# A change to a kernel

A Trainium2 kernel in raw Bass. Each change is traced through the code before it is run; then its result is given, and at the end why.

## The kernel

This version passes the check below. Parts that the changes do not touch are left out, as marked.

~~~python
from contextlib import ExitStack
import concourse.bass as bass
from concourse import mybir
P = 128
F32 = mybir.dt.float32
BF16 = mybir.dt.bfloat16
I32 = mybir.dt.int32
ALU = mybir.AluOpType
ACT = mybir.ActivationFunctionType
X = mybir.AxisListType.X
BIG = 1.0e30
NO_NODE = 8191.0
# ... lines 13 to 15 left out
def graph_layers(nc, x, xT, src, dst, etype, w0, w1, W, WT, attn_src, attn_dst, out):
    N, D = x.shape
    E = src.shape[0]
    R = W.shape[0]
    H, HD = attn_src.shape
    DC = D // P
    NT = -(-N // P) + 1
    NT += NT % 2
    NP_ = NT * P
    ET = -(-E // P)
    TAIL = E - (ET - 1) * P
    B = P // H
    NB = -(-(ET + NT - 2) // B)
    STEPS = B * NB
    BLK = -(-STEPS // P)
    KP = BLK * P
    FULL = (ET - 1) // P
    REST = (ET - 1) - FULL * P
    RH = R * H
    AW = D + H
    KW = 2 * P + 2
    SLOTS = B + 1
    assert D == H * HD and B * H == P
    BK = NT // 2
    SPAN = 2 * P
    KR = BLK * P
    FULLR = E // KR
    PP = 4
    TB = PP * BLK
    NBT = -(-(-(-E // KR)) // PP)
    HC = P // 2
# ... lines 47 to 53 stand in the diff
    def dram(name, shape, dt):
# ... lines 55 to 61 stand in the diff
    feat_d = dram("feat_d", [3, KP * P], BF16)
    last_d = dram("last_d", [1 + KP], F32)
    first_d = dram("first_d", [KP + 1], F32)
    whole_d = dram("whole_d", [2, KP], F32)
    level_d = dram("level_d", [KP // B, 2 * H * SLOTS], F32)
    with ExitStack() as ctx:
        def sb(name, shape, dt):
            return ctx.enter_context(nc.sbuf_tensor(name, shape, dt))
        def sem(name):
            return ctx.enter_context(nc.semaphore(name))
        nodes = sb("nodes", [P, NT * AW], F32)
        RW = 25600
        region = sb("region", [P, RW], F32)
        ZW = 4864 + NT * RH
        edge_z = sb("edge_z", [P, ZW], F32)
        type_t = sb("type_t", [P, KP], F32)
        local_t = sb("local_t", [P, KP], F32)
        idx_t = sb("idx_t", [P, KP], I32)
        ident = sb("ident", [P, P], F32)
        iota_row = sb("iota_row", [P, P], F32)
        iota_n = sb("iota_n", [P, SPAN], F32)
        nfeat = sb("nfeat", [P, P], BF16)
        pick = sb("pick", [P, H * SLOTS], F32)
        ones = sb("ones", [P, 1], F32)
        part = sb("part", [P, 1], F32)
        minus_half = sb("minus_half", [P, 2], F32)
# ... lines 88 to 93 stand in the diff
            n = 1
            for s in shape:
                n *= s
            v = base[:, at:at + n]
            names = "abcd"[:len(shape)]
            if len(shape) > 1:
                v = v.rearrange(f"p ({' '.join(names)}) -> p {' '.join(names)}",
                                **{k: s for k, s in zip(names, shape)})
            return v
        GA = 13312
        src_i = view(region, 0, KR).bitcast(I32)
        dst_i = view(region, KR, KR).bitcast(I32)
        loc_i = view(region, 2 * KR, KR).bitcast(I32)
        bt = view(region, 3 * KR, KR)
        v_row = view(region, 4 * KR, KR)
        q_row = view(region, 5 * KR, KR)
        count = [view(region, (6 + n) * KR, KR) for n in range(2)]
        place = [view(region, (8 + n) * KR, KR) for n in range(3)]
# ... lines 112 to 115 left out
        cnt, cols_f, cols_to, col_at, col_128, new_f, wins_to, base, start = [view(region, o + BK * n, BK) for n in range(9)]; o += 9 * BK
        cols_i = view(region, o, BK).bitcast(I32); o += BK
        ends_i = view(region, o, 2, BK).bitcast(I32); o += 2 * BK
        ends_f = view(region, o, 2, BK); o += 2 * BK
        wd = view(region, o, 2, BK); o += 2 * BK
        col_of = view(region, o, BLK, BK); o += BLK * BK
        assert o <= GA and P // PP == 8 * PP
        it_i = view(region, 8 * KR, KR).bitcast(I32)
        S_c = [view(region, COLS * n, COLS) for n in range(2)]
        halves = [view(region, 2 * KR + 2 * HC * n, 2, HC) for n in range(2)]
        q_i = view(region, 9 * KR, KR).bitcast(I32)
        w_f = view(region, 10 * KR, KR)
        masks = [view(region, GA + KR // 2 * t, KR // 2).bitcast(BF16) for t in range(BK)]
        iota_c = view(region, RW - COLS, COLS)
# ... lines 130 to 155 stand in the diff
        step_f = view(region, o, BLK, 4 * P); o += BLK * 4 * P
        firsts = view(region, o, KP); o += KP
        cmp = view(region, o, KP); o += KP
        step_local = view(region, o, BLK, P); o += BLK * P
        assert o <= GA
        o = 0
        dm = view(region, o, BLK, P + 1); o += BLK * (P + 1)
        valid = view(region, o, BLK, P); o += BLK * P
        kl_rows = view(region, o, BLK, KW); o += BLK * KW
# ... lines 165 to 230 left out
        fore = view(edge_z, o, H, SLOTS); o += H * SLOTS
        back = view(edge_z, o, H * SLOTS + 1); o += H * SLOTS + 1
        picked = [view(edge_z, o + H * SLOTS * n, H * SLOTS) for n in range(2)]; o += 2 * H * SLOTS
        hm = view(edge_z, o, 1); o += 1
        inits = view(edge_z, o, 2); o += 2
        top = view(edge_z, o, H); o += H
        drop = view(edge_z, o, H); o += H
        factor = view(edge_z, o, H); o += H
        fm = view(edge_z, o, H); o += H
        x1_back = [view(edge_z, o + 2 * D * h, 2, D) for h in range(2)]; o += 4 * D
        assert o <= 4864
        o = 0
# ... lines 243 to 267 stand in the diff
        feat_in = [sem(f"feat_in{h}") for h in range(2)]
        kl_in = [sem(f"kl_in{h}") for h in range(2)]
        links_in = [sem(f"links_in{h}") for h in range(2)]
        x1_in = [sem(f"x1_in{h}") for h in range(2)]
        stored = [sem(f"stored{h}") for h in range(2)]
        h_stored = [sem(f"h_stored{h}") for h in range(2)]
        gath = [[sem(f"gath{s}{q}") for q in range(4)] for s in range(4)]
        block = ctx.enter_context(nc.Block())
        ds = bass.ds
        ITN = NT // 2
        assert NT % 2 == 0
        SU = {}
        PS = {"wab": 1, "counts": 2, "v": 3, "wide": 3, "q": 8, "bucket": 9}
        IN = {"wab": 1, "v": 3, "wide": 7, "q": 9, "w_f": 10, "bucket": 12, "cells": 12}
        def in_pairs(eng, first, end, body):
            with eng.Fori(0, (end - first) // 2) as i:
                for n in range(first, first + 2):
                    body(2 * i + n, n % 2, i + n // 2)
            if (end - first) % 2:
                body(end - 1, (end - 1) % 2, (end - 1) // 2)
        def read_tiles(eng, row, at, n):
            regs = [eng.alloc_register(f"tile{k}_{nc.next_id()}") for k in range(n)]
            eng.load(regs, row[0:1, ds(at, n)])
            return [eng.snap(r, min_val=0, max_val=NT - 1) for r in regs]
# ... lines 292 to 298 stand in the diff
            for i in range(-1, NB + 1):
                body(i, i % 4, i // 4)
        def on_scalar(k):
            return k % 4 == 0
        def window_ready(eng, k):
            if on_scalar(k):
                eng.wait_ge(win_a, k // 4 + 1)
            else:
                eng.wait_ge(win_v, k - k // 4)
# ... lines 308 to 310 left out
        def _(v):
            n = [0]
            def do(ins):
                n[0] += 1
                ins.then_inc(setup, 1)
                v.wait_ge(setup, n[0])
            v.memset(src_i, NT * P).then_inc(pads_set, 1)
            v.memset(dst_i, 0).then_inc(pads_set, 1)
            v.memset(minus_half[:, :], -0.5).then_inc(pads_set, 1)
            v.wait_ge(iotas, 2)
# ... lines 321 to 350 left out
            v.tensor_copy(bt, loc_i).then_inc(bt_made, 1)
            v.wait_ge(bt_made, 1)
            for t in range(MASKED):
                v.tensor_scalar(masks[t], bt, float(t), 0.0, ALU.is_equal, ALU.add,
                                accum_out=cnt[:, t:t + 1]).then_inc(masked, 1)
# ... lines 356 to 358 left out
            v.scalar_tensor_tensor(out=v_row, in0=v_row, scalar=1.0, in1=count[0], op0=ALU.add,
                                   op1=ALU.mult).then_inc(v_made, 1)
            v.wait_ge(v_made, 1)
            v.wait_ge(sort_ps, PS["counts"])
# ... lines 363 to 368 left out
            do(v.tensor_tensor(col_at, cols_to, cols_f, ALU.subtract))
            do(v.tensor_scalar(col_128, col_at, float(P), None, ALU.mult))
            do(v.tensor_tensor(ends_i[:, 0, :], first_p, col_128, ALU.add))
            do(v.scalar_tensor_tensor(out=ends_i[:, 1, :], in0=past_p, scalar=float(HC - 1), in1=col_128,
                                      op0=ALU.add, op1=ALU.add))
            do(v.tensor_scalar(ends_i, ends_i, 6, None, ALU.logical_shift_right))
            do(v.tensor_copy(ends_f, ends_i))
            do(v.tensor_tensor(new_f, ends_f[:, 1, :], ends_f[:, 0, :], ALU.subtract))
            do(v.tensor_tensor_scan(wins_to, each, new_f, 0.0, ALU.mult, ALU.add))
            do(v.tensor_tensor(wd[:, 0, :], wins_to, new_f, ALU.subtract))
            do(v.tensor_tensor(base, ends_f[:, 0, :], wd[:, 0, :], ALU.subtract))
# ... lines 380 to 386 stand in the diff
            def put(t):
                v.wait_ge(scans, t + 1)
                if t >= 3:
# ... lines 390 to 403 stand in the diff
            do(v.tensor_reduce(goes_f, jumps, X, ALU.add))
            do(v.tensor_scalar(goes_i, goes_f, part[:, 0:1], None, ALU.add))
            do(v.tensor_scalar(col_i, goes_i, 1, None, ALU.logical_shift_right))
            do(v.tensor_scalar(odd_i, goes_i, 1, None, ALU.bitwise_and))
            do(v.tensor_copy(goes_col, col_i))
            SU["goes"] = n[0]
            do(v.tensor_copy(sides[:, 1, :], odd_i))
            do(v.tensor_scalar(sides[:, 0, :], sides[:, 1, :], -1.0, 1.0, ALU.mult, ALU.add))
            v.wait_ge(sort_in, IN["q"])
            v.tensor_scalar(w_i, q_i, 6, None, ALU.logical_shift_right).then_inc(wp_made, 1)
            v.tensor_scalar(p_i, q_i, HC - 1, None, ALU.bitwise_and).then_inc(wp_made, 1)
            v.wait_ge(wp_made, 2)
            v.wait_ge(sort_in, IN["v"])
# ... lines 417 to 422 stand in the diff
            def windows_of(k):
                if k >= 4:
                    v.wait_ge(moved, k - 3)
                v.tensor_tensor(win[k % 4], iota_row[:, 0:WW].unsqueeze(1).to_broadcast([P, TB, WW]),
                                w_i[:, TB * k:TB * k + TB].unsqueeze(2).to_broadcast([P, TB, WW]),
                                ALU.is_equal).then_inc(win_v, 1)
            def halves_of(k):
                v.wait_ge(moved, k + 1)
                if k >= 2:
                    v.wait_ge(o_ps, k - 1)
                v.tensor_tensor(halves[k % 2][0:WW, :, :], ps[0:WW, 2 + k % 2, 0:HC].unsqueeze(1).to_broadcast([WW, 2, HC]),
                                sides[0:WW, :, k].unsqueeze(2).to_broadcast([WW, 2, HC]), ALU.mult).then_inc(halves_made, 1)
# ... lines 435 to 447 left out
            for h in range(2):
                v.wait_ge(sort_in, IN["cells"] + h + 1)
                v.tensor_scalar(y_idx[:, h * OH:(h + 1) * OH], cells_i[:, h * OH:(h + 1) * OH], 9, None,
                                ALU.logical_shift_right).then_inc(y_ready, 1)
# ... lines 452 to 547 left out
            def whole_steps():
                v.wait_ge(firsts_io, 16 * 3)
                do(v.tensor_tensor(kl_rows[:, :, P + 1], kl_rows[:, :, KW - 1], kl_rows[:, :, P], ALU.mult))
                SU["kl"] = n[0]
            def link_rows():
                NBX = KP // B
                v.wait_ge(links_io, 16 * 4)
                v.memset(links_x, 0.0).then_inc(links_made, 1)
                v.wait_ge(links_made, 1)
                v.tensor_copy(links_x[0:NBX, 0, :, 1:SLOTS],
                              links_c[0:NBX, 0, :].unsqueeze(1).to_broadcast([NBX, H, B])).then_inc(links_made, 1)
                v.tensor_copy(links_x[0:NBX, 1, :, 0:B],
# ... lines 560 to 566 stand in the diff
                    v.wait_ge(segs0, k + 1)
                    if k:
                        v.wait_ge(added0, k)
                    into = sums0[:, ds(bucket[u] * (2 * D), 2 * D)]
                    v.tensor_tensor(into, ps[:, u, :], into, ALU.add).then_inc(added0, 1)
            for g in range(NG):
                if g % 4 == 0:
                    some = min(16, COLS - 4 * g)
                    v.load(bucket_regs[0:some], bucket_row[0:1, 4 * g:4 * g + some])
                    bucket = [v.snap(r, min_val=0, max_val=BK - 1) for r in bucket_regs[0:some]]
# ... lines 577 to 667 left out
            def add_sums(b, q, tile):
                for u in range(4):
                    at = B * b + 4 * q + u
# ... lines 671 to 784 left out
            def residual_sums(it, par, turns):
# ... lines 786 to 803 left out
                for h in range(2):
                    v.wait_ge(stats_made, 2 * (ITN + it) + h + 1)
                    v.sem_inc(stats_seen, 1)
                    v.bn_aggr(moments[par][:, h, :], stats[h][:, :]).then_inc(aggr_made, 1)
                v.wait_ge(aggr_made, 2 * (ITN + it) + 2)
                v.tensor_scalar(veps[par][:, :], moments[par][:, :, 1], LN_EPS, None, ALU.add).then_inc(veps_made, 1)
# ... lines 810 to 813 left out
        def _(sp):
            sp.wait_ge(pads_set, 2)
            for a, arr in ((src_i, src), (dst_i, dst)):
                sp.dma_start(a[0:FULLR, :], arr[0:FULLR * KR].rearrange("(p e) -> p e", e=KR)).then_inc(edges_in, 16)
                sp.dma_start(a[FULLR:FULLR + 1, 0:E - FULLR * KR],
                             arr[FULLR * KR:E].rearrange("(p e) -> p e", p=1)).then_inc(edges_in, 16)
            for a, att in enumerate((attn_src, attn_dst)):
                sp.dma_start(acol[:, a, :], att.rearrange("h d -> (h d)").rearrange("(c p) -> p c", p=P),
                             allow_slow_non_contiguous=True).then_inc(acol_in, 16)
            sp.dma_start(w_nat, W.rearrange("r (c p) f -> p r c f", p=P)).then_inc(w_in, 16)
            for a, w in enumerate((w1, w0)):
                sp.dma_start(w01[:, :, a * D:(a + 1) * D], w.rearrange("(c p) n -> p c n", p=P)).then_inc(w_in, 16)
            def load_chunk(it):
                if it >= 2:
                    sp.wait_ge(y_ps, 2 * (it - 1))
                some = min(2 * P, N - 2 * it * P)
                sp.dma_start(x_t[it % 2][:, :, 0:some], xT[:, 2 * it * P:2 * it * P + some]
                             .rearrange("(c p) n -> p c n", p=P)).then_inc(xt_in[it % 2], 16)
            load_chunk(0)
            load_chunk(1)
# ... lines 834 to 842 stand in the diff
                             arr[0:FULL * P * P].rearrange("(b p e) -> p b e", p=P, e=P)).then_inc(edges_in, 16)
                sp.dma_start(rows_i[0:REST, a, FULL, :],
                             arr[FULL * P * P:(ET - 1) * P].rearrange("(p e) -> p e", e=P)).then_inc(edges_in, 16)
                sp.dma_start(rows_i[REST:REST + 1, a, FULL, 0:TAIL],
                             arr[(ET - 1) * P:E].rearrange("(p e) -> p e", p=1)).then_inc(edges_in, 16)
            sp.wait_ge(setup, SU["rows"])
            sp.dma_start(edge_rows_d.rearrange("(b p) n -> p b n", p=P), rows_f).then_inc(rows_stored, 16)
            sp.wait_ge(setup, SU["tiles"])
            sp.dma_start(step_tile_d.rearrange("(b p) -> p b", p=P), j_i[:, 0:BLK],
                         allow_slow_non_contiguous=True).then_inc(steps_stored, 16)
            sp.wait_ge(steps_stored, 16)
            sp.dma_start(tile_row[:, :], step_tile_d.rearrange("(a k) -> a k", a=1)).then_inc(steps_stored, 16)
            sp.wait_ge(setup, SU["lasts"])
            sp.dma_start(last_d[0:1].rearrange("(a n) -> a n", a=1), dm[0:1, 0, 0:1]).then_inc(lasts_io, 16)
            sp.dma_start(last_d[1:1 + KP].rearrange("(b p) -> p b", p=P), dm[:, :, P],
                         allow_slow_non_contiguous=True).then_inc(lasts_io, 16)
            sp.wait_ge(lasts_io, 32)
            sp.dma_start(dm[:, :, 0], last_d[0:KP].rearrange("(b p) -> p b", p=P),
                         allow_slow_non_contiguous=True).then_inc(lasts_io, 16)
            sp.wait_ge(setup, SU["feats"])
            for a in range(3):
                sp.dma_start(feat_d[a, :].rearrange("(b p e) -> p b e", p=P, e=P), feats[a]).then_inc(feat_kept, 16)
            sp.wait_ge(setup, SU["firsts_kept"])
            sp.dma_start(first_d[KP:KP + 1].rearrange("(a n) -> a n", a=1), dm[0:1, 0, 0:1]).then_inc(firsts_io, 16)
            sp.dma_start(first_d[0:KP].rearrange("(b p) -> p b", p=P), kl_rows[:, :, 0],
                         allow_slow_non_contiguous=True).then_inc(firsts_io, 16)
            sp.wait_ge(firsts_io, 32)
# ... lines 870 to 911 left out
            def load_steps(b, par):
                sp.wait_ge(st_ps, 4 * b + 4)
                sp.dma_start(feat[par][0:3, :], feat_d[:, ds(B * P * b, B * P)]).then_inc(feat_in[par], 16)
                sp.wait_ge(peaked, b + 1)
# ... lines 916 to 919 left out
            def load_x1(it, par):
                sp.wait_ge(sum_made, it + 1)
                sp.dma_start(x1_back[par], x1_d[ds(2 * it * P, 2 * P), :]
                             .rearrange("(t p) n -> p t n", p=P)).then_inc(x1_in[par], 16)
            def store_out(it):
                for h in range(2):
                    sp.wait_ge(fin_made, 2 * it + h + 5)
# ... lines 927 to 931 left out
                store_out(it - 2)
            in_pairs(sp, 2, ITN, last_pair)
            store_out(ITN - 2)
            sp.wait_ge(fin_made, NT - 2 + 5)
            sp.dma_start(out[(NT - 2) * P:N, :], fin[0][0:N - (NT - 2) * P, :]).then_inc(stored[0], 16)
            sp.wait_ge(stored[0], 16 * ((NT - 2) // 2 + 2))
            sp.wait_ge(stored[1], 16 * ((NT - 2) // 2 + 1))
        @block.gpsimd
        def _(g):
# ... lines 941 to 951 stand in the diff
                g.tensor_tensor(at[k % 3], at[k % 3], v_col[:, TB * k:TB * k + TB].unsqueeze(2).to_broadcast([P, TB, HC]),
                                ALU.mult).then_inc(at_filled, 1)
            node_bound = g.snap(g.to_reg(NP_ - 1))
            row_bound = g.snap(g.to_reg(NP_ * R - 1))
            def gather_columns(c):
                if c >= RING:
                    g.wait_ge(segs0, 4 * (c - RING) + 4)
                g.sem_inc(pool_turns, 1)
                for u in range(4):
# ... lines 961 to 967 stand in the diff
                for b in range(BLK):
                    g.indirect_dma_start(step_f[:, b, :], None, edge_rows_d,
                                         bass.IndirectOffsetOnAxis(ap=i_i[:, b:b + 1], axis=0),
                                         bounds_check=KP - 1, oob_is_err=True).then_inc(step_rows, 16)
            for h in range(2):
                g.wait_ge(y_stored[h], 16 * ((ITN + 1 - h) // 2))
            g.wait_ge(y_ready, 1)
            for c in range(NG):
                if 4 * c <= OH < 4 * c + 4:
                    g.wait_ge(y_ready, 2)
# ... lines 978 to 980 left out
            def inverse_deviation(it, par):
                g.wait_ge(veps_made, it + 1)
                g.tensor_tensor(rstd[par][:, :], veps[par][:, :], minus_half[:, :], ALU.pow).then_inc(rstd_made, 1)
            in_pairs(g, 0, ITN, lambda it, par, turns: inverse_deviation(it, par))
            for h in range(2):
                g.wait_ge(h_stored[h], 16 * (ITN + 1))
            ha_rows = ha_d.rearrange("n (r w) -> (n r) w", w=AW)
            def gather(b, s):
                for q in range(4):
                    g.wait_ge(segs, B * b + 4 * q + 4)
                    g.sem_inc(pool_turns, 1)
                    for u in range(4):
                        k = 4 * q + u
                        g.indirect_dma_start(rows[s][:, k, :], None, ha_rows,
                                             bass.IndirectOffsetOnAxis(ap=idx_t[:, B * b + k:B * b + k + 1], axis=0),
                                             bounds_check=row_bound, oob_is_err=True).then_inc(gath[s][q], 16)
# ... lines 997 to 999 left out
            def finish(it, par, turns):
                g.wait_ge(veps_made, ITN + it + 1)
                g.tensor_tensor(rstd[par][:, :], veps[par][:, :], minus_half[:, :], ALU.pow).then_inc(rstd_made, 1)
            in_pairs(g, 0, ITN, finish)
        @block.scalar
        def _(a):
            a.wait_ge(setup, SU["iotas"])
            a.wait_ge(bt_made, 1)
            for t in range(MASKED, BK):
                k = t - MASKED
                if k >= 2:
                    a.wait_ge(counted, k - 1)
                a.activation(place[1 + k % 2], bt, ACT.Abs, bias=iota_row[:, t:t + 1], scale=-1.0).then_inc(s_near, 1)
                a.wait_ge(s_near, k + 1)
                a.activation(masks[t], place[1 + k % 2], ACT.Relu, bias=ones[:, 0:1], scale=-1.0,
                             accum_out=cnt[:, t:t + 1]).then_inc(counted, 1)
            a.wait_ge(sort_ps, PS["wab"])
            wps = ps[:, 6, 0:DC * 2 * RH].rearrange("p (c r a h) -> p c r a h", c=DC, r=R, a=2)
            for c in range(DC):
                a.copy(wab[:, c, 0:RH].rearrange("p (r h) -> p r h", r=R), wps[:, c, :, 0, :])
                last = a.copy(wab[:, c, RH:2 * RH].rearrange("p (h r) -> p r h", r=R), wps[:, c, :, 1, :])
            last.then_inc(sort_in, 1)
            def by_blocks(row):
                return row.rearrange("p (t b) -> p b t", b=BLK)
            a.wait_ge(sort_ps, PS["v"])
            for n, blocks in enumerate((slice(0, 4), slice(4, BLK))):
                a.copy(by_blocks(v_col)[:, blocks, :],
                       ps[:, 2 + n, 0:(blocks.stop - blocks.start) * P].rearrange("p (b t) -> p b t", t=P)).then_inc(sort_in, 1)
            for n in range(4):
# ... lines 1029 to 1043 stand in the diff
                       ps[:, 6 + n, 0:(blocks.stop - blocks.start) * P].rearrange("p (b t) -> p b t", t=P)).then_inc(sort_in, 1)
            a.wait_ge(wp_made, 2)
            a.copy(w_f, w_i).then_inc(sort_in, 1)
            a.wait_ge(sort_in, IN["w_f"])
            def windows_of(k):
                if k >= 4:
                    a.wait_ge(moved, k - 3)
                to = win[k % 4]
                for j in range(TB):
                    last = a.activation(to[:, j, :], iota_row[:, 0:WW], ACT.Abs, bias=w_f[:, TB * k + j:TB * k + j + 1],
                                        scale=-1.0)
                last.then_inc(s_near, 1)
                a.wait_ge(s_near, BK - MASKED + k // 4 + 1 + max(k - 2, 0))
                a.activation(to, to, ACT.Relu, bias=ones[:, 0:1], scale=-1.0).then_inc(win_a, 1)
            def columns_of(k):
                if k >= 2:
                    a.wait_ge(o_ps, k - 1)
                a.activation(S_c[k % 2], iota_c, ACT.Abs, bias=goes_col[:, k:k + 1], scale=-1.0).then_inc(s_near, 1)
                a.wait_ge(s_near, BK - MASKED + k + 1 + (k + 6) // 4)
                a.activation(S_c[k % 2], S_c[k % 2], ACT.Relu, bias=ones[:, 0:1], scale=-1.0).then_inc(s_made, 1)
            a.wait_ge(setup, SU["goes"])
            windows_of(0)
            for k in range(NBT):
# ... lines 1067 to 1069 left out
                if k == 2:
                    a.wait_ge(sort_ps, PS["bucket"])
# ... lines 1072 to 1187 left out
        def _(t):
            t.wait_ge(setup, SU["blk"])
            t.wait_ge(w_in, 48)
            for fc in range(DC):
                for r in range(R):
                    for c in range(DC):
                        mm = t.matmul(ps[:, 6, fc * 2 * RH + r * 2 * H:fc * 2 * RH + (r + 1) * 2 * H],
                                      lhsT=w_nat[:, r, c, fc * P:(fc + 1) * P], rhs=blk[:, c, :],
                                      start=(c == 0), stop=(c == DC - 1))
            mm.then_inc(sort_ps, 1)
            t.wait_ge(masked, MASKED)
            t.wait_ge(counted, BK - MASKED)
            for n, lhsT in enumerate((earlier, batch_first, batch_past, ones[:, 0:1].to_broadcast([P, P]))):
                mm = t.matmul(ps[:, 7, BK * n:BK * n + BK], lhsT=lhsT, rhs=cnt, start=True, stop=True)
            mm.then_inc(sort_ps, 1)
            def turn_rows(row, bank):
                for b in range(BLK):
                    mm = t.transpose(ps[:, bank + b // 4, (b % 4) * P:(b % 4) * P + P], row[:, b * P:b * P + P], ident[:, :])
                return mm
            t.wait_ge(v_made, 1)
            turn_rows(v_row, 2).then_inc(sort_ps, 1)
            t.wait_ge(setup, SU["wd"])
            t.wait_ge(sort_in, IN["wab"])
            for n in range(4):
                for k in range(8 * n, 8 * n + 8):
                    mm = t.matmul(ps[:, 4 + n, 2 * BK * (k - 8 * n):2 * BK * (k - 8 * n) + 2 * BK],
# ... lines 1214 to 1229 stand in the diff
            def move(k):
                t.wait_ge(at_filled, k + 1)
                window_ready(t, k)
                if k >= 2:
                    t.wait_ge(halves_made, k - 1)
                else:
                    t.wait_ge(sort_in, IN["v"])
                for j in range(TB):
                    mm = t.matmul(ps[0:WW, 2 + k % 2, 0:HC], lhsT=win[k % 4][:, j, :], rhs=at[k % 3][:, j, :],
                                  start=(j == 0), stop=(j == TB - 1))
                mm.then_inc(moved, 1)
            def settle(k):
                t.wait_ge(halves_made, k + 1)
                t.wait_ge(s_made, k + 1)
                for h in range(2):
                    mm = t.matmul(ps[:, 4 + h, 0:OH], lhsT=halves[k % 2][0:WW, :, :].rearrange("p s n -> p (s n)"),
                                  rhs=S_c[k % 2][0:WW, h * OH:(h + 1) * OH], start=(k == 0), stop=(k == NBT - 1))
                mm.then_inc(o_ps, 1)
            for k in range(NBT):
# ... lines 1249 to 1255 stand in the diff
                    mm.then_inc(sort_ps, 1)
                if k:
                    settle(k - 1)
# ... lines 1259 to 1272 stand in the diff
                for b in range(BLK):
                    mm = t.matmul(ps[:, 4 + b // 4, (b % 4) * P:(b % 4) * P + P], lhsT=cf[:, b:b + 1].to_broadcast([P, P]),
                                  rhs=ident[:, :], start=True, stop=True)
                mm.then_inc(firsts_made, 1)
            def turn_tables(b):
                t.wait_ge(setup, SU["local"])
                if b >= 2:
                    t.wait_ge(tables_out, b - 1)
                    t.wait_ge(local_out, b - 1)
                for n in range(2):
                    t.transpose(ps[:, 4 + b % 2, n * P:n * P + P], step_f[:, b, (n + 2) * P:(n + 3) * P], ident[:, :])
                t.transpose(ps[:, 6 + b % 2, 0:P], step_local[:, b, :], ident[:, :]).then_inc(tables_ps, 1)
# ... lines 1285 to 1290 left out
            t.sem_inc(xt_ps, 2)
            t.wait_ge(wT_in, 16)
            t.wait_ge(tables_out, BLK)
            t.wait_ge(local_out, BLK)
            t.wait_ge(steps_stored, 32)
            t.wait_ge(added0, COLS)
            def turn_nodes(it, par):
                t.wait_ge(xn_made, 2 * it + 6)
                t.wait_ge(xts_made, it + 1)
                for h in range(2):
                    for c in range(DC):
                        mm = t.transpose(ps[:, 2, (h * DC + c) * P:(h * DC + c + 1) * P],
                                         xn[par][:, h, c * P:(c + 1) * P], ident[:, :])
                mm.then_inc(xt_ps, 1)
            def tables(it, par):
                t.wait_ge(xts_made, it + 2)
                for h in range(2):
                    tile = 2 * it + h
                    for q in range(4):
                        t.wait_ge(h_copied, 4 * tile + q + 1)
                        for c in range(DC):
                            mm = t.matmul(ps[:, 4 + q, :], lhsT=xts[par][:, h, c, :],
# ... lines 1313 to 1315 left out
                    for c in range(DC):
                        mm = t.matmul(ps[:, 3, 0:2 * RH], lhsT=xts[par][:, h, c, :], rhs=wab[:, c, :],
# ... lines 1318 to 1341 left out
            def destination_scores(b, q, tile):
# ... lines 1343 to 1347 left out
                for u in range(4):
                    mm = t.matmul(ps[:, 5 + q % 2, RH * u:RH * u + RH], lhsT=st[q % 2][:, u, :],
# ... lines 1350 to 1358 left out
            def batch(i, s, t4):
# ... lines 1360 to 1381 left out
                if c:
                    t.wait_ge(run_made, i + 1)
                    t.wait_ge(hm_made, i + 1)
                    for n, col in enumerate((run[:, P - 1:P], hm)):
                        mm = t.matmul(ps[:, 7, n * P:n * P + P], lhsT=col.to_broadcast([P, P]), rhs=ident[:, :],
# ... lines 1387 to 1420 left out
~~~

## The check

Each version is built for the chip and then run in the instruction-level simulator with its race detector on. The run must end, and the outputs must be finite and agree with the reference within bounds. A version can fail by a data race, a semaphore race, a deadlock, NaN or inf, wrong values, a read of memory that it has not written, or a refusal by the build. The simulator fills memory that was never written with NaN and refuses most reads of bytes that still belong to an earlier tile. The race detector takes semaphore waits and drains, with what follows from them, as order. Queue order serves between TensorE's matmuls and transposes, except in the row-tile case below; on another engine it does not order a compute instruction's write after an earlier compute instruction's read, whatever the distance. It also counts as data races, when nothing orders them, two engines on one PSUM bank and 32-partition quadrant, reads included; two matmuls from different row tiles of one tiling mode into one bank and quadrant; and two Pool instructions in which different Q7 cores both read or both write the same 16 partitions, the cores being counted from each operand's start partition. A wait on an engine's compute instruction covers its earlier compute instructions. Most reads of SBUF or PSUM bytes last written under another tensor's name are refused, padding included.

## Change 1, to the kernel above

~~~diff
--- before.py
+++ after.py
@@ -47,7 +47,8 @@
     WW = (TB * P + BK * (2 * HC - 2)) // HC
     COLS = -(-((E + BK * (P - 1)) // P) // 8) * 8
     NG = COLS // 4
-    RING = 8
+    RING = 6
+    PARTS = 3
     OH = COLS // 2
     MASKED = 13
     assert WW <= P and COLS <= KR and OH <= 512 and E <= P * KR and NP_ * 512 < 2 ** 24
@@ -55,7 +56,7 @@
         return nc.dram_tensor(name, shape, dt, kind="Internal").ap()
     edge_rows_d = dram("edge_rows_d", [KP, 4 * P], F32)
     step_tile_d = dram("step_tile_d", [KP], I32)
-    y_d = dram("y_d", [NP_, D], F32)
+    y_d = dram("y_d", [NP_, PARTS * D], BF16)
     ha_d = dram("ha_d", [NP_, R * AW], F32)
     x1_d = dram("x1_d", [NP_, D], F32)
     kl_d = dram("kl_d", [KP * H, KW], F32)
@@ -88,6 +89,7 @@
         iota8 = sb("iota8", [P, R], F32)
         tile_row = sb("tile_row", [1, KP], I32)
         bucket_row = sb("bucket_row", [1, KR], I32)
+        y_more = sb("y_more", [P, PARTS * D], F32)
         wab = sb("wab", [P, DC, 2 * RH], F32)
         ps = ctx.enter_context(nc.psum_tensor("ps", [P, 8, 512], F32))
         def view(base, at, *shape):
@@ -130,26 +132,30 @@
         cells_i = iota_c.bitcast(I32)
         assert BK * KR // 2 <= RW - GA - COLS and 2 * COLS <= 2 * KR
         win = [view(region, GA + TB * WW * n, TB, WW) for n in range(3)] + [view(region, 3 * KR, TB, WW)]
-        at = [view(region, GA + 3 * TB * WW, TB, HC), view(region, 3 * KR + TB * WW, TB, HC),
-              view(edge_z, 2 * COLS, TB, HC)]
+        at = [view(region, GA + 3 * TB * WW, TB, HC), view(region, 3 * KR + TB * WW, TB, HC)]
         assert GA + 3 * TB * WW + TB * HC <= RW - COLS and 3 * KR + TB * (WW + HC) <= 9 * KR
-        assert TB * HC <= 2 * DC * D + 4 * DC * P
         o = 0
         y_idx = view(edge_z, o, COLS).bitcast(I32); o += COLS
         y_local = view(edge_z, o, COLS); o += COLS
         w01 = view(edge_z, o, DC, 2 * D); o += 2 * DC * D
         x_t = [view(edge_z, o + 2 * DC * P * n, DC, 2 * P) for n in range(2)]; o += 4 * DC * P
-        y_two = [view(edge_z, o + 2 * D * n, 2, D) for n in range(2)]; o += 4 * D
+        y_two = [v.bitcast(BF16).rearrange("p (t a n) -> p t a n", t=2, a=PARTS)
+                 for v in (view(edge_z, o, PARTS * D), view(edge_z, o + PARTS * D, PARTS * D), y_more[:, :])]
+        o += 2 * PARTS * D
         misc = view(edge_z, o, 512); o += 512
-        w_i = view(edge_z, o, KR).bitcast(I32); o += KR
-        p_i = view(edge_z, o, KR).bitcast(I32); o += KR
-        v_col = view(edge_z, o, KR); o += KR
-        assert o <= ZW
+        at.append(view(edge_z, o, TB, HC))
+        y_rest = [view(edge_z, o + 2 * D * n, 2, D) for n in range(2)]; o += TB * HC
+        assert 4 * D <= TB * HC
+        assert o <= ZW and KR <= KP
+        w_i, p_i, v_col = idx_t[:, 0:KR], local_t[:, 0:KR].bitcast(I32), type_t[:, 0:KR]
         w_nat = view(nodes, NT * D - R * DC * D, R, DC, D)
         sums0 = view(nodes, 0, NT * D)
-        rows0 = [view(region, GA + 4 * D * n, 4, D) for n in range(RING)]
-        sel0 = [view(region, GA + 4 * D * RING + 4 * SPAN * n, 4, SPAN) for n in range(4)]
-        assert GA + 4 * D * RING + 16 * SPAN <= RW
+        rows0 = [view(region, GA + 2 * PARTS * D * n, 2 * PARTS * D).bitcast(BF16)
+                 .rearrange("p (u n) -> p u n", u=4) for n in range(RING)]
+        o = GA + 2 * PARTS * D * RING
+        sel0 = [view(region, o + 2 * SPAN * n, 2 * SPAN).bitcast(BF16)
+                .rearrange("p (u n) -> p u n", u=4) for n in range(4)]
+        assert o + 8 * SPAN <= RW
         o = 0
         rows_i = view(region, o, 3, BLK, P).bitcast(I32); o += 3 * BLK * P
         rows_f = view(region, o, BLK, 4 * P); o += BLK * 4 * P
@@ -243,25 +249,25 @@
         den = view(region, o, 2, 2, H); o += 4 * H
         res = [view(region, o + 2 * D * h, 2, D) for h in range(2)]; o += 4 * D
         fin = [view(region, o + D * h, D) for h in range(2)]; o += 2 * D
-        names = """pads_set edges_in acol_in w_in iotas setup sort_ps sort_in y_ps y_done y_kept bt_made masked counted v_made
-            wd_made cells_made scans places summed wp_made at_made at_filled win_v win_a moved halves_made s_near s_made
-            o_ps y_ready segs0 sel0_near sel0_made added0 pool_turns rows_stored firsts_made step_rows steps_stored
-            tables_ps tables_out local_out lasts_io feat_kept firsts_io kl_kept links_io links_made wT_in relu_made
-            stats_made stats_seen aggr_made veps_made rstd_made xn_made xt_ps xts_made ab_ps ab_copied h_made h_copied
-            begun mask_made st_ps st_made b_made prod_made bsel_made z_made zl_made turned sloped run_made
-            hm_made lev_ps lev_in swept picked_made fore_made drop_made carry_kept peaked shifted factors fm_made fm_ps
-            scaled exps w_turned w_ready aparts sel_made acc_zero msgs segs added den_made rden_made res_made sum_made
-            fin_made""".split()
-        (pads_set, edges_in, acol_in, w_in, iotas, setup, sort_ps, sort_in, y_ps, y_done, y_kept, bt_made, masked,
-         counted, v_made, wd_made, cells_made, scans, places, summed, wp_made, at_made, at_filled, win_v, win_a, moved,
-         halves_made, s_near, s_made, o_ps, y_ready, segs0, sel0_near, sel0_made, added0, pool_turns, rows_stored,
-         firsts_made, step_rows, steps_stored, tables_ps, tables_out, local_out, lasts_io, feat_kept, firsts_io,
-         kl_kept, links_io, links_made, wT_in, relu_made, stats_made, stats_seen, aggr_made, veps_made, rstd_made,
-         xn_made, xt_ps, xts_made, ab_ps, ab_copied, h_made, h_copied, begun, mask_made, st_ps, st_made,
-         b_made, prod_made, bsel_made, z_made, zl_made, turned, sloped, run_made, hm_made, lev_ps, lev_in, swept,
-         picked_made, fore_made, drop_made, carry_kept, peaked, shifted, factors, fm_made, fm_ps, scaled, exps,
-         w_turned, w_ready, aparts, sel_made, acc_zero, msgs, segs, added, den_made, rden_made, res_made, sum_made,
-         fin_made) = [sem(n) for n in names]
+        names = """pads_set edges_in acol_in w_in iotas setup sort_ps sort_in y_ps y_high y_left y_mid y_done bt_made
+            masked counted v_made wd_made cells_made scans places summed wp_made at_made at_filled win_v win_a moved
+            halves_made s_near s_made o_ps y_ready segs0 sel0_near sel0_made added0 pool_turns rows_stored firsts_made
+            step_rows steps_stored tables_ps tables_out local_out lasts_io feat_kept firsts_io kl_kept links_io links_made
+            wT_in relu_made stats_made stats_seen aggr_made veps_made rstd_made xn_made xt_ps xts_made ab_ps ab_copied
+            h_made h_copied begun mask_made st_ps st_made b_made prod_made bsel_made z_made zl_made turned sloped
+            run_made hm_made lev_ps lev_in swept picked_made fore_made drop_made carry_kept peaked shifted factors fm_made
+            fm_ps scaled exps w_turned w_ready aparts sel_made acc_zero msgs segs added den_made rden_made res_made
+            sum_made fin_made""".split()
+        (pads_set, edges_in, acol_in, w_in, iotas, setup, sort_ps, sort_in, y_ps, y_high, y_left, y_mid, y_done,
+         bt_made, masked, counted, v_made, wd_made, cells_made, scans, places, summed, wp_made, at_made, at_filled,
+         win_v, win_a, moved, halves_made, s_near, s_made, o_ps, y_ready, segs0, sel0_near, sel0_made, added0,
+         pool_turns, rows_stored, firsts_made, step_rows, steps_stored, tables_ps, tables_out, local_out, lasts_io,
+         feat_kept, firsts_io, kl_kept, links_io, links_made, wT_in, relu_made, stats_made, stats_seen, aggr_made,
+         veps_made, rstd_made, xn_made, xt_ps, xts_made, ab_ps, ab_copied, h_made, h_copied, begun,
+         mask_made, st_ps, st_made, b_made, prod_made, bsel_made, z_made, zl_made, turned, sloped, run_made, hm_made,
+         lev_ps, lev_in, swept, picked_made, fore_made, drop_made, carry_kept, peaked, shifted, factors, fm_made, fm_ps,
+         scaled, exps, w_turned, w_ready, aparts, sel_made, acc_zero, msgs, segs, added, den_made, rden_made, res_made,
+         sum_made, fin_made) = [sem(n) for n in names]
         xt_in = [sem(f"xt_in{h}") for h in range(2)]
         y_stored = [sem(f"y_stored{h}") for h in range(2)]
         x1_kept = [sem(f"x1_kept{h}") for h in range(2)]
@@ -292,7 +298,7 @@
         def ring(s, turn, by):
             return (s + by) % 4, turn + (s + by) // 4
         def turns0(s, q):
-            return (NG - 1 - (4 * q + s)) // RING + 1 if q < 2 else 0
+            return (NG - 1 - (4 * q + s)) // RING + 1 if 4 * q + s < RING else 0
         def is_batch(b):
             return not isinstance(b, int) or 0 <= b < NB
         def in_batches(eng, body):
@@ -380,7 +386,7 @@
             do(v.tensor_copy(wd[:, 1, :], base))
             do(v.tensor_tensor(wd[:, 1, 1:BK], base[:, 1:BK], base[:, 0:BK - 1], ALU.subtract))
             do(v.scalar_tensor_tensor(out=start, in0=base, scalar=float(-HC), in1=before_p, op0=ALU.mult, op1=ALU.add))
-            do(v.scalar_tensor_tensor(out=start, in0=start, scalar=-1.0, in1=col_128, op0=ALU.add, op1=ALU.add))
+            do(v.tensor_tensor(start, start, col_128, ALU.add))
             SU["wd"] = n[0]
             v.wait_ge(masked, MASKED)
             v.wait_ge(counted, BK - MASKED)
@@ -390,14 +396,26 @@
                     v.wait_ge(summed, t - 2)
                 v.scalar_tensor_tensor(out=place[t % 3], in0=bt, scalar=float(t), in1=count[t % 2],
                                        op0=ALU.is_equal, op1=ALU.mult).then_inc(places, 1)
+            def less_high(it):
+                if it >= 2:
+                    v.wait_ge(y_done, it - 1)
+                for h in range(2):
+                    tile = 2 * it + h
+                    v.wait_ge(y_high, tile + 1)
+                    v.tensor_tensor(y_rest[it % 2][:, h, :], ps[:, tile % 3, 0:D], y_two[it % 3][:, h, 0, :],
+                                    ALU.subtract).then_inc(y_left, 1)
             for t in range(BK):
                 if t >= 2:
                     v.wait_ge(places, t - 1)
-                v.tensor_tensor_scan(count[t % 2], ones[:, 0:1].to_broadcast([P, KR]), masks[t], start[:, t:t + 1],
-                                     ALU.mult, ALU.add).then_inc(scans, 1)
+                v.tensor_tensor_scan(count[t % 2], masks[t], masks[t], start[:, t:t + 1],
+                                     ALU.add, ALU.max).then_inc(scans, 1)
                 if t >= 1:
                     put(t - 1)
+                if t >= 2:
+                    less_high(t - 2)
             put(BK - 1)
+            for it in range(BK - 2, ITN):
+                less_high(it)
             v.wait_ge(sort_in, IN["wide"])
             do(v.scalar_tensor_tensor(out=jumps, in0=wide[:, :, 0:BK], scalar=part[:, 0:1], in1=wide[:, :, BK:2 * BK],
                                       op0=ALU.is_le, op1=ALU.mult))
@@ -417,6 +435,8 @@
             def places_of(k):
                 if k >= 3:
                     v.wait_ge(moved, k - 2)
+                elif k == 2:
+                    v.wait_ge(y_done, ITN)
                 tiles = slice(TB * k, TB * k + TB)
                 v.tensor_tensor(at[k % 3], iota_row[:, 0:HC].unsqueeze(1).to_broadcast([P, TB, HC]),
                                 p_i[:, tiles].unsqueeze(2).to_broadcast([P, TB, HC]), ALU.is_equal).then_inc(at_made, 1)
@@ -560,7 +580,6 @@
                               links_c[0:NBX, 1, :].unsqueeze(1).to_broadcast([NBX, H, B])).then_inc(links_made, 1)
             bucket_regs = [v.alloc_register(f"bucket{k}") for k in range(16)]
             v.wait_ge(sort_in, IN["bucket"])
-            v.wait_ge(y_done, NT)
             def add_columns(g, bucket):
                 for u in range(4):
                     k = 4 * g + u
@@ -834,9 +853,9 @@
             for it in range(ITN):
                 if it + 2 < ITN:
                     load_chunk(it + 2)
-                sp.wait_ge(y_kept, 2 * it + 2)
+                sp.wait_ge(y_done, it + 1)
                 sp.dma_start(y_d[2 * it * P:2 * it * P + 2 * P, :].rearrange("(t p) n -> p t n", p=P),
-                             y_two[it % 2]).then_inc(y_stored[it % 2], 16)
+                             y_two[it % 3].rearrange("p t a n -> p t (a n)")).then_inc(y_stored[it % 2], 16)
             sp.wait_ge(pads_set, 6)
             for a, arr in enumerate((dst, src, etype)):
                 sp.dma_start(rows_i[:, a, 0:FULL, :],
@@ -941,11 +960,19 @@
             g.iota(it_i, [[1, KR]], base=0, channel_multiplier=0).then_inc(iotas, 1)
             g.iota(pt_i, [[0, 1]], base=0, channel_multiplier=1).then_inc(iotas, 1)
             g.wait_ge(places, 1)
-            g.tensor_copy(q_row, place[0]).then_inc(summed, 1)
+            g.tensor_scalar(q_row, place[0], -1.0, None, ALU.add).then_inc(summed, 1)
+            def less_mid(it):
+                g.wait_ge(y_mid, 2 * it + 2)
+                g.tensor_tensor(y_two[it % 3][:, :, 2, :], y_rest[it % 2], y_two[it % 3][:, :, 1, :],
+                                ALU.subtract).then_inc(y_done, 1)
             for t in range(1, BK):
                 g.wait_ge(places, t + 1)
                 g.wait_ge(summed, t)
                 g.tensor_tensor(q_row, q_row, place[t % 3], ALU.add).then_inc(summed, 1)
+                if t >= 2:
+                    less_mid(t - 2)
+            for it in range(BK - 2, ITN):
+                less_mid(it)
             g.wait_ge(sort_in, IN["v"])
             for k in range(NBT):
                 g.wait_ge(at_made, k + 1)
@@ -961,7 +988,7 @@
                     k = 4 * c + u
                     g.indirect_dma_start(rows0[c % RING][:, u, :], None, y_d,
                                          bass.IndirectOffsetOnAxis(ap=y_idx[:, k:k + 1], axis=0),
-                                         bounds_check=node_bound, oob_is_err=True).then_inc(gath[c % 4][c % RING // 4], 16)
+                                         bounds_check=node_bound, oob_is_err=True).then_inc(gath[c % RING % 4][c % RING // 4], 16)
             def gather_step_rows():
                 g.wait_ge(setup, SU["tiles"])
                 g.wait_ge(rows_stored, 16)
@@ -1029,15 +1056,21 @@
                 a.wait_ge(sort_ps, PS["wide"] + n + 1)
                 a.copy(wide[:, 8 * n:8 * n + 8, :],
                        ps[:, 4 + n, 0:16 * BK].rearrange("p (k n) -> p k n", k=8)).then_inc(sort_in, 1)
-            def keep_products(tile):
-                par, h = tile // 2 % 2, tile % 2
+            def keep_high(tile):
+                it, h = tile // 2, tile % 2
                 a.wait_ge(y_ps, tile + 1)
-                if tile >= 4 and h == 0:
-                    a.wait_ge(y_stored[par], 16 * ((tile // 2 - 2) // 2 + 1))
-                a.copy(y_two[par][:, h, :], ps[:, tile % 2, 0:D]).then_inc(y_kept, 1)
-                a.copy(sums0[:, tile * D:(tile + 1) * D], ps[:, tile % 2, D:2 * D]).then_inc(y_done, 1)
-            for tile in range(NT):
-                keep_products(tile)
+                if it >= 3 and h == 0:
+                    a.wait_ge(y_stored[(it - 3) % 2], 16 * ((it - 3) // 2 + 1))
+                a.copy(y_two[it % 3][:, h, 0, :], ps[:, tile % 3, 0:D])
+                a.copy(sums0[:, tile * D:(tile + 1) * D], ps[:, tile % 3, D:2 * D]).then_inc(y_high, 1)
+            def keep_mid(tile):
+                a.wait_ge(y_left, tile + 1)
+                a.copy(y_two[tile // 2 % 3][:, tile % 2, 1, :], y_rest[tile // 2 % 2][:, tile % 2, :]).then_inc(y_mid, 1)
+            for tile in range(NT + 2):
+                if tile < NT:
+                    keep_high(tile)
+                if tile >= 2:
+                    keep_mid(tile - 2)
             a.wait_ge(sort_ps, PS["q"])
             for n, blocks in enumerate((slice(0, 4), slice(4, BLK))):
                 a.copy(by_blocks(q_i)[:, blocks, :],
@@ -1214,16 +1247,20 @@
                                   lhsT=ident[:, PP * k:PP * k + 1].to_broadcast([P, P]),
                                   rhs=wd.rearrange("p a n -> p (a n)"), start=True, stop=True)
                 mm.then_inc(sort_ps, 1)
-            for tile in range(NT):
+            def products(tile):
                 it, h = tile // 2, tile % 2
                 if h == 0:
                     t.wait_ge(xt_in[it % 2], 16 * (it // 2 + 1))
-                if tile >= 2:
-                    t.wait_ge(y_done, tile - 1)
+                if tile >= 3:
+                    t.wait_ge(y_left, tile - 2)
+                elif tile == 2:
+                    t.wait_ge(sort_in, IN["v"])
                 for c in range(DC):
-                    mm = t.matmul(ps[:, tile % 2, :], lhsT=x_t[it % 2][:, c, h * P:(h + 1) * P], rhs=w01[:, c, :],
+                    mm = t.matmul(ps[:, tile % 3, :], lhsT=x_t[it % 2][:, c, h * P:(h + 1) * P], rhs=w01[:, c, :],
                                   start=(c == 0), stop=(c == DC - 1))
                 mm.then_inc(y_ps, 1)
+            for tile in range(NT):
+                products(tile)
             t.wait_ge(summed, BK)
             t.wait_ge(sort_in, IN["wide"])
             turn_rows(q_row, 6).then_inc(sort_ps, 1)
@@ -1249,7 +1286,7 @@
                 move(k)
                 if k == 1:
                     t.wait_ge(setup, SU["bucket"])
-                    t.wait_ge(y_done, NT)
+                    t.wait_ge(y_left, NT)
                     for b in range(BLK):
                         mm = t.matmul(ps[0:1, b // 4, (b % 4) * P:(b % 4) * P + P], lhsT=b_f[:, b:b + 1], rhs=ident[:, :],
                                       start=True, stop=True)
@@ -1259,14 +1296,16 @@
             settle(NBT - 1)
             t.wait_ge(sort_in, IN["bucket"])
             def sum_columns(c):
-                t.wait_ge(gath[c % 4][c % RING // 4], 64 * (c // RING + 1))
+                t.wait_ge(gath[c % RING % 4][c % RING // 4], 64 * (c // RING + 1))
                 t.wait_ge(sel0_made, c + 1)
                 for u in range(4):
                     if c:
                         t.wait_ge(added0, 4 * (c - 1) + u + 1)
                     for h in range(2):
-                        mm = t.matmul(ps[:, u, h * D:(h + 1) * D], lhsT=sel0[c % 4][:, u, h * P:(h + 1) * P],
-                                      rhs=rows0[c % RING][:, u, :], start=True, stop=True)
+                        for a in range(PARTS):
+                            mm = t.matmul(ps[:, u, h * D:(h + 1) * D], lhsT=sel0[c % 4][:, u, h * P:(h + 1) * P],
+                                          rhs=rows0[c % RING][:, u, a * D:(a + 1) * D], start=(a == 0),
+                                          stop=(a == PARTS - 1))
                     mm.then_inc(segs0, 1)
             def first_edges():
                 t.wait_ge(setup, SU["firsts"])
~~~

### Trace

1. Hunks in order.
- `RING` 8 to 6, `PARTS = 3`.
- `y_d` becomes `[NP_, PARTS * D]` BF16.
- New SBUF tensor `y_more`.
- `at[2]` moves behind `misc` and shares bytes with the new `y_rest`. `y_two` becomes three BF16 buffers. `w_i`, `p_i`, `v_col` move to `idx_t`, `local_t`, `type_t`. `rows0` and `sel0` become BF16.
- `y_kept` goes; `y_high`, `y_left`, `y_mid` arrive.
- `turns0` is rewritten for six slots.
- `start` loses its -1, and the scan becomes add, max.
- VectorE gains `less_high`, Pool `less_mid`, ScalarE `keep_high` and `keep_mid`.
- `places_of(2)` waits on `y_done`; VectorE's `y_done >= NT` wait goes.
- SP stores wait `y_done`.
- Pool subtracts 1 in `q_row`; the `gath` index changes.
- PE products use banks 0 to 2; segment sums take three matmuls.

2. Layout. With `D = 256` (two products fill a 512-column bank), each `y_two` is 768 words, or 1536 BF16, which is 2*3*256. A `rows0` slot is 1536 words, or 4*768 BF16. Six slots take 9216 and four `sel0` slots of 512 take 2048: 11264 of the 12288 after `GA`, less than the old 12288. `y_more` adds 3 KiB and `edge_z` keeps its size. `4 * D <= TB * HC` and `o <= ZW` are asserted; whether they hold depends on left-out dimensions. For `TB = 20`, `COLS` near 640 and `RH = 64`, `edge_z` needs about 6.65K words of 6.9K.

3. Semaphore names. Is the tuple in the order of the string? Both read `y_ps y_high y_left y_mid y_done bt_made masked`, and the rest follow in one order. The count grows by two.

4. Scan. The state becomes max(mask + state, mask), which equals state + mask only while state is at least 0. Can `start` be negative? It is `before_p - 64*base + col_128`, with `base = ends_f[0] - (wins_to - new_f)` and `ends_f[0]` the floor of (`first_p` + `col_128`)/64. As names and masks show, `before_p` is at least `first_p`, so the floor's multiple is not above the position, and earlier windows only add. `start` is at least 0, so max changes nothing.

5. The missing -1. A real edge's count is one higher and Pool's `tensor_scalar(q_row, place[0], -1.0, ...)` removes it once. A padding edge matches no tile, so q is -1 instead of 0 or more. Its `w_i` is 0xFFFFFFFF >> 6 = 67108863, matching no `iota_row[:, 0:WW]`; on ScalarE, Relu(1 - 6.7e7) is 0. `p_i` is 63, harmless under a zero window.

6. PSUM banks 0 to 2. Bank 2 held the turned `v_row`. Product tile 2 waits `sort_in >= 3`, after both `v_col` copies. Tile 3 returns to bank 0 and waits `y_left >= 1`; tile 31 waits 29, the subtraction of tile 28. `less_high` waited `y_high >= tile + 1`, posted by ScalarE's second copy, so ScalarE and VectorE do not meet in one bank. The Trainium skill makes such read pairs a collision, so this wait matters. `move(0)` writes bank 2 after `at_filled`, which follows VectorE's last `less_high` through `at_made`. The bucket matmuls wait `y_left >= NT`.

7. `y_rest`. `less_high(0)` and `(1)` take fresh halves. `less_high(2)` waits `y_done >= 1`, which is `less_mid(0)`, itself after `y_mid >= 2`; so both readers of half 0 are done. The last, `it = ITN-1`, waits ITN-2 in the same way. `at[2]` is first written in `places_of(2)` after `y_done >= ITN`, so all `y_rest` accesses are over.

8. `y_two`. Buffer 0 is reused at it=3 after `y_stored[0] >= 16`. Could store 2 supply part of that count? Store 2 needs `y_done >= 3`, hence `y_mid >= 6`, which is `keep_mid(5)`, issued at loop tile 7, behind `keep_high(6)` where the wait stands. Only store 0 can count. In the middle, it=8 waits `y_stored[1] >= 48` for store 5; store 7 needs `keep_mid(15)`, behind `keep_high(16)`. The warning about two DMAs filling one count is met. All three parts are written before a store: high by `y_high`, mid by `y_mid`, low by `y_done`.

9. Deadlock. At t=2 VectorE runs scan 2, put 1, `less_high(0)`, which needs products 0 and 1; PE reached them after `SU["wd"]`, set before the scans. Product 3 needs `y_left >= 1`, given. At t=5 `less_high(3)` waits `y_done >= 2`: `less_mid(1)` in Pool iteration 3 needs `places >= 4`, posted by put 3 at t=4, and `y_mid >= 4`, from `keep_mid(3)` at loop tile 5, whose product needs only `y_left >= 3`. ScalarE's it=3 wait needs `less_mid(0)`, Pool iteration 2. The tail: `less_high(BK-1)` needs `less_mid(BK-3)` in iteration BK-1, after put BK-1, already issued. `ITN` equals `BK`. No cycle. SP's `load_chunk(it + 2)` before store `it` waits for product 2*it+1 only.

10. The removed VectorE wait. `add_columns` reads `sums0` from ScalarE. The last `less_high` waited `y_high >= NT`, which is posted by the `sums0` copy, so the data is ordered.

11. Moved operands. `v_col` is written by ScalarE before `sort_in` 3, `w_i` and `p_i` by VectorE before `wp_made`. The readers finish before the moves. Later writers of `type_t`, `local_t` and `idx_t` are left out; `tables_ps` comes from PE after the moves, which would order such writers. The base names stay the same for writer and reader.

12. Ring of six. Slots map to gath (0..3, 0), (0, 1), (1, 1); Pool and PE use the same formula. Column 6 waits `segs0 >= 4` and PE waits `gath[0][0] >= 128`. `turns0` counts exactly the columns of slot 4q+s, and slots 6 and above give 0, fitting later waits.

13. Numbers. Three BF16 parts keep about fp32 precision, and a 0/1 selector in BF16 is exact. The `sel0` writer is left out; if it keeps |iota - local| there, integers to 255 are exact in BF16. The two column groups of a bank run one after the other, so the second `start` clearing bits harms no finished data. Pool touches no PSUM. VectorE takes one PSUM input, writes fp32 to SBUF.

14. Weighing. No printed line gives a fault. The riskiest access is the reuse of `y_two[it % 3]` beside in-flight stores; `a.wait_ge(y_stored[(it - 3) % 2], 16 * ((it - 3) // 2 + 1))` closes it, with `keep_mid` two tiles behind. What remains is left-out users of the moved buffers. The forecast is a pass.

Verdict before the run: it passes the check (chance of passing: 82 in 100).

### Result

The version passed the check. It also gave the right result on a Trainium2 chip.

## Why change 1 passed

A near version deadlocked:

~~~text
DeadlockException: Deadlock detected!
simulate(): machine quiescent with 11 timeline(s) still parked — deadlock:
  Core 0: PL waits for DVE, DVE waits for PL.
  The program has branches, so an instruction said to be still to come may never run.
  Core 0: PL is stuck at I-24441 (EventSemaphore, just before kernel.py:969): places (Sem120) is 4 and must be >= 5. DVE I-213 (TensorScalarPtr, kernel.py:395) would add 1, but comes 5 instructions after I-205, where DVE is stuck; 20 more instructions would add to it.
[cut]
~~~

From that version to this one (the hunks that bear on the fault; 6 others are left out):

~~~diff
--- before.py
+++ after.py
@@ -968,7 +970,7 @@
                 g.wait_ge(summed, t)
                 g.tensor_tensor(q_row, q_row, place[t % 3], ALU.add).then_inc(summed, 1)
-                if t >= 4:
-                    less_mid(t - 4)
-            for it in range(BK - 4, ITN):
+                if t >= 2:
+                    less_mid(t - 2)
+            for it in range(BK - 2, ITN):
                 less_mid(it)
             g.wait_ge(sort_in, IN["v"])
~~~

VectorE and Pool wait on each other in the count loop. At trip t VectorE runs `put(t - 1)` and then `less_high(t - 2)`, which does `v.wait_ge(y_done, it - 1)` and so needs `less_mid(t - 4)`. In this version Pool issues that call in its iteration t-2, after `g.wait_ge(places, t + 1)` with value t-1, and `put(t - 2)` posted that value at VectorE trip t-1. The lines `if t >= 2: less_mid(t - 2)` keep the order free of a cycle.

The near version used `less_mid(t - 4)`. At t=4 VectorE has posted four places and `less_high(2)` needs `y_done` 1. `less_mid(0)` stood in Pool iteration 4, behind places >= 5, and `put(4)` comes only at VectorE t=5. The message shows this: PL parked with `places` at 4, needing 5, and I-213 still to come behind I-205, where DVE is stuck. That I-205 is the `y_done` wait is likely; the message does not name its semaphore.

The rule comes from the code: the increment that meets a wait must not depend on anything the waiter issues after that wait. The third `y_two` buffer changes ScalarE's wait, which is not in the reported cycle. Two buffers with the shorter lag: not run.

The trace in hindsight. The forecast was right. Step 9 decided it: it takes `less_high(3)`, finds `less_mid(1)` in Pool iteration 3 behind places >= 4, already posted by put 3 at t=4, and closes the tail too. Step 2 is false in "6.65K words of 6.9K": the message gives 4 + 1 + 20 = 25 puts, so BK is 25, NT is 50, and at that step's RH=64 `ZW` is 4864 + 3200 = 8064 words; the need, 7600 words with `TB` 28 and `COLS` 856, still fits. Step 14 names `y_two` reuse as riskiest, while the near run broke at the Pool lag that step 9 had closed. Steps 2, 4, 11 and 13 rested on left-out lines or assumed sizes; the pass settles the `edge_z` fit, the later users of the moved buffers and the `sel0` writer.

To carry over. When two engines' unrolled loops each carry delayed side work with waits both ways, write for each wait which trip of the other engine posts it, and check that this trip needs nothing the waiter issues later; a longer lag on one side can close the cycle.
